# A change to a kernel

A Trainium2 kernel in raw Bass for eight cores. Each change is traced through the code before it is run; then its result is given, and at the end why.

## The inputs

From the reference program:

~~~python
kernel_name = 'mk_adaln_d1_jaxref_r8_8dbf39'
~~~

The reference program's inputs, by name, type and shape, before any split over the cores:

~~~text
L0_attn_x: float32 [8, 512, 128]
L0_attn_in_proj_w: float32 [256, 128]
L0_attn_in_proj_b: float32 [256]
L0_attn_conv_w: float32 [128, 1, 4]
L0_attn_conv_b: float32 [128]
L0_attn_A_log: float32 [128, 32]
L0_attn_B_w: float32 [32, 128]
L0_attn_B_b: float32 [32]
L0_attn_C_w: float32 [32, 128]
L0_attn_C_b: float32 [32]
L0_attn_dt_w: float32 [128, 128]
L0_attn_dt_b: float32 [128]
L0_attn_out_w: float32 [128, 128]
L0_attn_out_b: float32 [128]
L0_attn_ln_g: float32 [128]
L0_attn_ln_beta: float32 [128]
L0_ffn_Wg: float32 [128, 16]
L0_ffn_W1: float32 [16, 128, 256]
L0_ffn_b1: float32 [16, 256]
L0_ffn_W11: float32 [16, 128, 256]
L0_ffn_b11: float32 [16, 256]
L0_ffn_W2: float32 [16, 256, 128]
L0_ffn_b2: float32 [16, 128]
L0_ffn_Ws1: float32 [128, 512]
L0_ffn_bs1: float32 [512]
L0_ffn_Ws11: float32 [128, 512]
L0_ffn_bs11: float32 [512]
L0_ffn_Ws2: float32 [512, 128]
L0_ffn_bs2: float32 [128]
L0_c: float32 [8, 128]
L0_wmod: float32 [128, 768]
~~~

## The kernel

This version passes the check below. Parts that the changes do not touch are left out, as marked.

~~~python
from contextlib import ExitStack
import numpy as np
import concourse.bass as bass
from concourse import mybir
F32 = mybir.dt.float32
F32R = mybir.dt.float32r
ALU = mybir.AluOpType
ACT = mybir.ActivationFunctionType
AX = mybir.AxisListType
CORES = 8
T, D, N = 512, 128, 32
E, H, HS = 16, 256, 512
P = 128
TT = T // P
NB = 2
TB = T // NB
BT = TB // P
CHUNK = 64
KC = TB // CHUNK
DL = P // N
TILES = D // DL
G = 4
UNITS = TILES // G
SHARED = HS // H
NE = SHARED + E
MH = H // P
WE = 2 * H + MH * D + 2 * MH
XPAD, KW = 2, 4
EPS = 1e-5
LIMIT = 10.0
HUGE = 3e38
CONST = dict(ct=P, cols=16, ident=P, win=2 * D, wdt=D, wb=P, wc=P, alog_d=N, restart=TB, wout=D, wg=E,
             lng=D, lnb=D, order=E, ysel=2 * N - DL, sel=N, alog_t=TILES)
IN_B, CONV_W, CONV_B, B_B, C_B, DT_B, OUT_B, BS2 = 0, 2, 6, 7, 8, 9, 10, 11
SIZES = [6, 7, 7, 6, 6]
FIRST = [sum(SIZES[:i]) for i in range(len(SIZES))]
NG = len(SIZES)
GM = max(SIZES)
STEPS = NB * NG
NU = STEPS * KC
HALF = NU // NB
SEG = 2 * CHUNK + 1
BRING = CRING = 3
IRING = 2
SRING = 4
GRING = 4
WE_B1, WE_B11 = WE - 2 * MH, WE - MH
EARLY_W = 0
AHEAD = 3
OWN_HOME, SPLIT0 = 9, 5
NBIAS, LOW = NE * MH, 64
KB = LOW + NBIAS
class Chain:
    def __init__(self, eng, sem):
        self.eng, self.sem, self.n = eng, sem, 0
    def __call__(self, ins):
        ins.then_inc(self.sem, 1)
        self.n += 1
    def wait(self, but=0):
        self.eng.wait_ge(self.sem, self.n - but)
def schedule():
    def share(n, k):
        return range(-(-n * k // KC), -(-n * (k + 1) // KC))
    def sums(u):
        step, k = divmod(u, KC)
        if k < 2 and (step == 0 or step % NG == 0):
            return [("ysum", (step - 1, range(SIZES[-1]), 3, 4))] if step and k == 0 else []
        of = step - 1 if k < 2 else step
        n = SIZES[of % NG]
        out = [("ysum", (of, range(n // 2) if k % 2 == 0 else range(n // 2, n), 2 - k // 2 * 2, 4 - k // 2 * 2))]
        return out + [("ysum", (of, range(n), 2, 3))] * (k == 3 and step % NG == NG - 1)
    def unit(u, beside=(), experts=None, late=(), before_d=(), last=False):
        step, k = divmod(u, KC)
        x = experts
        out = []
        if u < HALF:
            out += [("d", u), ("seed", u)]
        else:
            if x is not None:
                out += [("hid", x)] + [("h11", x + 1)] * (x + 1 < NE)
            out += [("seed", u)]
        if u == 1:
            out += [("ub", 2), ("ub", 3)]
        elif u != 2 and u + 1 < NU:
            out += [("ub", u + 1)]
        if u > 1:
            out += [("prod", 0 if u == 2 else u - 1), ("wc", u)]
        out += sums(u)
        if x is not None and not last:
            out += [("second", x)]
        if u >= HALF:
            out += list(before_d) + [("d", u)]
        ahead = u + (2 if u < HALF - 1 else 1)
        if ahead < NU and u != HALF - 2:
            out += [("exp", ahead)]
        if u == 1:
            out += [("wc", 0), ("wc", 1)]
        out += list(beside)
        if x is not None:
            out += q(x + 2) * (x + 2 < NE) + h1(x + 4) * (x + 4 < NE)
        if k == 0:
            out += [("load_b", step + BRING - 1)] * (BRING <= step + BRING - 1 < STEPS)
        if k == KC - 1:
            out += [("load_c", step + CRING - 1)] * (CRING <= step + CRING - 1 < STEPS)
        if step + 1 < STEPS:
            n = SIZES[(step + 1) % NG]
            out += [("inv", (step + 1, j))
                    for j in (share(n, k) if step else range(AHEAD + (n - AHEAD) * max(k - 1, 0) // (KC - 1) * (k > 0),
                                                             AHEAD + (n - AHEAD) * k // (KC - 1)))]
        out += [("scan", u)]
        if u == 2:
            out += [("prod", 1)]
        if k == KC - 1 and u < HALF:
            out += [("save", u)]
        return out + list(late)
    def h1(x):
        return [("h1", x), ("act1", x)]
    def q(x):
        return [("q", x), ("gate", x)]
    def second_half(x):
        out = [("h11", x + 1)] * (NE + 1 < x + 1 < NB * NE) + [("hid", x)]
        if x + 2 < NB * NE:
            out += h1(x + 2)
        out += [("gate_t", 1)] * (x == NE + SHARED)
        out += [("second", x)] + [("acc_from", 1)] * (x == NE + SHARED) + [("acc", x - 1)] * (x > NE + SHARED)
        return out
    items = [("exp", 0), ("ub", 0), ("steps", 1), ("exp", 1), ("ratios", 0)]
    w = EARLY_W
    for u in range(HALF):
        beside = {0: [("inv", (0, j)) for j in range(SIZES[0])] + [("inv", (1, j)) for j in range(AHEAD)], 4: [("store_rows", 1), ("load_bias", 0)], 6: [("soft", 1)],
                  7: [("sums", 1)], 8: [("mods", 0)], 9: [("guards", 0)], 10: [("bias", 0)], 12: [("brows", 0)],
                  14: [("bias_low", 0)], 16: [("res", 0)]}.get(u, [])
        if u >= 4 and w < NE:
            beside = beside + [("load_w", w)]
            w += 1
        if u % 2 == 0 and 0 <= u // 2 - 5 < SPLIT0:
            beside = beside + [("hi", u // 2 - 5), ("lo", u // 2 - 5)]
        items += unit(u, beside)
    first = [([], [("gate_y", 0), ("mid0", 0)]),
             ([("warm", 6), ("mid1", 0)], [("mid2", 0), ("warm", 6)]),
             ([("mid3", 0), ("logits", 0), ("h1", 0), ("h1", 1)], [("low_h2", 0), ("mid4", 0), ("act1", 0), ("act1", 1)]),
             ([("mid5", 0), ("gate_t", 0)], [("h11", 0)] + q(0) + q(1) + h1(2) + h1(3) + [("gate_rows", 0)])]
    x = 0
    for u in range(HALF, NU):
        v = u - HALF
        weights = [("load_w", w)] if w < NE else []
        w += len(weights)
        if SPLIT0 + v < NE:
            weights = weights + [("hi", SPLIT0 + v), ("lo", SPLIT0 + v)]
        if v < len(first):
            items += unit(u, weights + first[v][0], None, first[v][1], [("norm2", 0)] * (v == 2))
        else:
            items += unit(u, weights, x, last=u == NU - 1)
            x += 1
    items += [("prod", NU - 1)] + sums(NU) + [("gate_y", 1), ("res", 1)]
    rest = [[("hid", y)] + [("h11", y + 1)] * (y + 1 < NE) + [("second", y)] for y in range(x, NE)]
    mids = [[("mid0", 1), ("second", x - 1)], [("mid1", 1)], [("mid2", 1)], [("norm2", 1), ("mid3", 1)]]
    for j, m in enumerate(mids):
        items += m
        if rest:
            items += rest.pop(0)
            if not rest:
                items += [("warm", 6)]
        if j == 3:
            items += [("low_h2", 1)]
    for r in rest:
        items += r
    items += [("h1", NE), ("logits", 1), ("h1", NE + 1), ("h11", NE), ("h11", NE + 1), ("mid4", 1), ("act1", NE), ("act1", NE + 1), ("mid5", 1)]
    for y in range(NE, NB * NE):
        items += second_half(y) + [("fin", 0)] * (y == NE + 1)
    items += [("acc", NB * NE - 1), ("fin", 1)]
    return items
def build(nc, x, consts, wmod, wexp, b2, out):
    items = schedule()
    with ExitStack() as ctx:
        def sb(name, cols, dt=F32, parts=P):
            return ctx.enter_context(nc.sbuf_tensor(name, [parts, cols], dt))
        def bank(name, n=1):
            return ctx.enter_context(nc.psum_tensor(name, [P, 512 * n], F32))
        def sem(name):
            return ctx.enter_context(nc.semaphore(name))
        at, o = {}, 0
        for k, w in CONST.items():
            at[k] = (o, o + w)
            o += w
        loaded = at["ysel"][0]
        cs = sb("cs", loaded)
        def cst(name):
            a, z = at[name]
            return cs[:, a:z]
        def col(i, rows=slice(0, P)):
            return cs[rows, at["cols"][0] + i:at["cols"][0] + i + 1]
        b2_sb = sb("b2_sb", D, F32, E)
        bias_sb = sb("bias_sb", NE * 2 * MH)
        bcols = [sb(f"bcols{i}", KB) for i in range(2)]
        brows = [sb(f"brows{i}", P, F32R) for i in range(2)]
        bsel = sb("bsel", NBIAS, F32R)
        X, sct = sb("X", T), sb("sct", P)
        mc = sb("mc", 8)
        SA, CA, SB, CB, SAB = (mc[:, i:i + 1] for i in range(5))
        gab = sb("gab", 2 * D)
        gg, gbias = sb("gg", D), sb("gbias", D)
        XG, X2 = sb("XG", T), X
        st, mv, ve, rstd, mexp = sb("st", 6 * TT), sb("mv", 2 * TT), sb("ve", TT), sb("rstd", TT), sb("mexp", TT)
        hbT, ZG = sb("hbT", T), sb("ZG", T)
        CC, U = sb("CC", T), sb("U", T)
        kap = sb("kap", NB * KC)
        bcb = sb("bcb", 1)
        absA, negA = sb("absA", N), sb("negA", N)
        R = [sb(f"R{b}", KC * N) for b in range(NB)]
        SC = sb("SC", N)
        DD = [sb(f"DD{i}", GM * SEG) for i in range(2)]
        yg = sb("yg", TB)
        om, X2n = sb("om", TB), sb("X2n", TB)
        h2T = sb("h2T", TB)
        lg, pick1, pick2, rp, ex, gt = (sb(n, BT * E) for n in ("lg", "pick1", "pick2", "rp", "ex", "gt"))
        top, top2, place, gsum, grec = (sb(n, BT) for n in ("top", "top2", "place", "gsum", "grec"))
        gT = [sb(f"gT{b}", TB, F32, E) for b in range(NB)]
        GR = [sb(f"GR{i}", TB)[:, :] for i in range(GRING)]
        acc = sb("acc", TB)
        S = [sb(f"S{i}", MH * TB) for i in range(SRING)]
        HID = [sb(f"HID{i}", MH * TB) for i in range(2)]
        fy = sb("fy", TB)
        y_order = sb("y_order", P)
        h2H, h2L = sb("h2H", TB, F32R), sb("h2L", TB, F32R)
        Bt, Ct, IV = ([sb(f"{name}{i}", GM * TB) for i in range(count)]
                      for name, count in (("Bt", BRING), ("Ct", CRING), ("IV", IRING)))
        W1H = [sb(f"W1H{e}", 2 * H, F32R) for e in range(OWN_HOME)]
        with ExitStack() as early:
            def once(name, cols, parts=P):
                return early.enter_context(nc.sbuf_tensor(name, [parts, cols], F32))
            Wall = once("WE", NE * WE)
            W = [Wall[:, k * WE:(k + 1) * WE] for k in range(NE)]
            wmod_sb, sgn, mag = once("wmod_sb", 6 * D), once("sgn", 2 * D), once("mag", 2 * D)
            Xn, hT, XC = once("Xn", T), once("hT", T), once("XC", T + KW - 1)
            XS, DT, C0, BC = once("XS", T), once("DT", T), once("C0", T), once("BC", T, 2 * N)
        Wlow = sb("WL", NE * WE, F32R)
        W1L = [Wlow[:, e * WE:e * WE + 2 * H] for e in range(NE)]
        W1H = [t[:, :] for t in W1H + [sb(f"W1H{e}", 2 * H, F32R) for e in range(OWN_HOME, NE)]]
        EB = [bank(f"e_{i}", 2) for i in range(2)]
        YSA = bank("y_sum")
        F0 = bank("f0")
        F12 = bank("f12", 2)
        F = [F0, F12[:, 0:512], F12[:, 512:1024]]
        HT_PS, XC_PS, Z_PS = F[0], [F[1], F[2]], YSA
        MOD_PS, MODR_PS, MODC_PS = EB[0][:, 0:512], F[0], F[0][:, 2 * D:2 * D + 2]
        DT_PS = [EB[1][:, 0:TB], YSA[:, 0:TB]]
        BC_PS = [EB[1][:, 512:512 + TB], YSA[:, TB:2 * TB]]
        B0_PS = F[1][:, 0:SIZES[0] * CHUNK]
        XC_PARTS = [slice(0, TB + 2 * KW), slice(TB + 2 * KW, T)]
        O_PS = [F[0], EB[0][:, 0:512]]
        H2_PS = [F[1], EB[1][:, 0:512]]
        LG_PS = [F[2], EB[0][:, 512:1024]]
        GT_PS = [F[2], EB[1][:, 0:512]]
        WARM_PS = F[2][:, 0:TB]
        YACC = [YSA[:, TB:2 * TB], EB[1][:, 512:512 + TB]]
        Y_PS = [EB[0][:, 0:TB], YSA[:, 0:TB]]
        def eb(u):
            return [EB[0], EB[1], F12][u % 3] if u < HALF else EB[u % 2]
        def eb_before(u):
            return u - (3 if u < HALF else 2)
        def h1_bank(x):
            return F[x % 2][:, :]
        def h11_bank(x):
            b, e = divmod(x, NE)
            return [F[2][:, :], EB[0][:, 512:1024]][e % 2 if b else 0]
        BCD = nc.dram_tensor("bc_rows", (NB * 2 * N, TB), F32).ap()
        GD = nc.dram_tensor("gate_rows", (E, TB), F32).ap()
        names = """ld_x ld_ct ld_id ld_c1 ld_c2 ld_m1 ld_m2 dve_own act_own mexp_set d_set xc_set var_ready rstd_ready
            xn_ready xg_done sct_ready mod_ps modr_ps modc_ready hT_ps hT_ready inp_ps xc_ready z_ready
            conv_done xs_ready dt_ps bc_ps dtv_ready dte_ready dtl_ready bc_ready c_ready u_ready kap_ready r_ready
            abs_in abs_ready exp_done inv_done ub_done wc_done d_done prod_done ysum_done yg_done
            o_ps x2_ready xn2_ready h2T_ps h2T_ready lg_ps lg_read lgd_ready ex_ready gt_ready gT_ps gT_ready gd_stored
            h1_ps h11_ps a1_ready sg_ready acc_done b2_ps acc_set q_done hid_done second_done out_ready stored order_ready
            bcols_ready bsel_ready brows_ps bhi_ready brows_ready
            bias_in gab_in modb_ready pool_own b0_ps ub0_done h2H_ready h2L_ready hi_ready lo_ready""".split()
        sems = {n: sem(n) for n in names}
        b_loaded = [sem(f"b_loaded{i}") for i in range(BRING)]
        w_loaded = [sem(f"w_loaded{e}") for e in range(NE)]
        c_loaded = [sem(f"c_loaded{i}") for i in range(CRING)]
        g_loaded = [sem(f"g_loaded{i}") for i in range(GRING)]
        bc_stored = [sem(f"bc_stored{i}") for i in range(NB)]
        def s(name):
            return sems[name]
        def blk(t, b):
            return t[:, b * TB:(b + 1) * TB]
        def tiles(ap, w=D):
            return ap.rearrange("p (j d) -> p j d", d=w)
        def where(u):
            step, k = divmod(u, KC)
            b, g = divmod(step, NG)
            return step, k, b, FIRST[g], SIZES[g]
        def inverses_before(step):
            return sum(SIZES[j % NG] for j in range(step))
        def segs(t, n):
            return t[:, 0:n * SEG].rearrange("p (n e) -> p n e", e=SEG)
        def chunk(t, n, k):
            return t[:, 0:n * TB].rearrange("p (n t) -> p n t", t=TB)[:, :, k * CHUNK:(k + 1) * CHUNK]
        def gate_row(eng, x):
            n = x - SHARED
            if n >= GRING:
                eng.wait_ge(s("sg_ready"), n - GRING + 1)
            eng.dma_start(GR[n % GRING], GD[n:n + 1, :].broadcast_to([P, TB])
                         ).then_inc(g_loaded[n % GRING], 16)
        block = ctx.enter_context(nc.Block())
        @block.sync
        def _(sp):
            def consts_in(a, z, done):
                sp.dma_start(cs[:, a:z], consts[:, a:z]).then_inc(s(done), 16)
            sp.dma_start(X[:, :], x).then_inc(s("ld_x"), 16)
            consts_in(at["ident"][0], at["wdt"][0], "ld_id")
            sp.wait_ge(s("ld_x"), 16)
            consts_in(at["wdt"][0], at["wout"][0], "ld_c1")
            consts_in(at["wout"][0], loaded, "ld_c2")
            sp.dma_start(b2_sb[:, :], b2).then_inc(s("ld_c2"), 16)
            def rows(step, row0, tile):
                b, g = divmod(step, NG)
                n0, n = FIRST[g], SIZES[g]
                r0 = b * 2 * N + row0 + n0
                src = BCD[r0:r0 + n, :].rearrange("n t -> (n t)")
                return sp.dma_start(tile[:, 0:n * TB], src.unsqueeze(0).broadcast_to([P, n * TB]))
            def store_rows(b):
                sp.wait_ge(s("bc_ready"), b + 1)
                sp.dma_start(BCD[b * 2 * N:(b + 1) * 2 * N, :], blk(BC, b)).then_inc(bc_stored[b], 16)
                sp.wait_ge(bc_stored[b], 16)
            def load_w(k):
                sp.dma_start(W[k], wexp[k]).then_inc(w_loaded[k], 16)
# ... lines 328 to 330 left out
            for i in range(BRING):
                rows(i, 0, Bt[i]).then_inc(b_loaded[i], 16)
                rows(i, N, Ct[i]).then_inc(c_loaded[i], 16)
            for what, i in items:
                if what == "load_b":
                    sp.wait_ge(s("d_done"), KC * (i - BRING + 1))
# ... lines 337 to 349 left out
                elif what == "fin":
                    sp.wait_ge(s("out_ready"), i + 1)
                    sp.dma_start(blk(out, i), blk(X2, i)).then_inc(s("stored"), 16)
            sp.wait_ge(s("stored"), 16 * NB)
        @block.gpsimd
        def _(pool):
# ... lines 356 to 367 left out
            def inv_std(n, w):
                pool.wait_ge(s("var_ready"), n + 1)
                gp.tensor_tensor(rstd[:, 0:w], ve[:, 0:w], mexp[:, 0:w], ALU.pow).then_inc(s("rstd_ready"), 1)
            inv_std(0, TT)
            pool.wait_ge(s("ld_id"), 16)
            gp.tensor_copy(y_order[:, :].rearrange("p (g u l) -> p g u l", g=G, l=DL),
                           cst("ident").rearrange("p (u g l) -> p g u l", g=G, l=DL)).then_inc(s("order_ready"), 1)
            gp.tensor_tensor(bsel[:, :], cst("ident")[:, 0:NBIAS], cst("ident")[:, LOW:KB], ALU.add
                             ).then_inc(s("bsel_ready"), 1)
            for what, i in items:
                if what == "ub" and i:
                    step, k, b, n0, n = where(i)
# ... lines 380 to 402 left out
                    own.wait()
                    own(gp.tensor_tensor(gab[:, :], sgn[:, :], mag[:, :], ALU.mult))
                    own.wait()
                    own(gp.tensor_tensor(gg[:, :], gab[:, 0:D], cst("lng"), ALU.mult))
                    own(gp.tensor_tensor(gbias[:, :], gab[:, 0:D], cst("lnb"), ALU.mult))
                elif what == "bias":
                    pool.wait_ge(s("bias_in"), 16)
                    for layer in range(2):
                        for r0 in (0, LOW):
                            gp.tensor_copy(bcols[layer][:, r0:r0 + NBIAS].rearrange("p (e m) -> p e m", m=MH),
                                           bias_sb[:, :].rearrange("p (e b) -> p e b", e=NE)[:, :, layer * MH:(layer + 1) * MH]
                                           ).then_inc(s("bcols_ready"), 1)
                elif what == "mid1":
                    inv_std(1 + 2 * i, BT)
                elif what == "mid2":
                    inv_std(2 + 2 * i, BT)
                elif what == "lo":
                    pool.wait_ge(s("hi_ready"), i + 1)
                    gp.tensor_tensor(W1L[i], W[i][:, 0:2 * H], W1H[i].bitcast(F32), ALU.subtract).then_inc(s("lo_ready"), 1)
                elif what == "gate" and i >= SHARED:
                    n = i - SHARED
                    t = tiles(S[i % SRING][:, :], TB)
                    pool.wait_ge(s("q_done"), i + 1)
                    pool.wait_ge(g_loaded[n % GRING], 16 * (n // GRING + 1))
                    gp.tensor_tensor(t, t, GR[n % GRING].unsqueeze(1).broadcast_to([P, MH, TB]), ALU.mult
                                     ).then_inc(s("sg_ready"), 1)
        @block.tensor
        def _(pe):
            mm, tr = nc.tensor.matmul, nc.tensor.transpose
            ident = cst("ident")
            pe.wait_ge(s("sct_ready"), 1)
            pe.wait_ge(s("ld_m1"), 16)
            for m in range(2):
                last = mm(MOD_PS[:, m:m + 1], wmod_sb[:, m * D:(m + 1) * D], sct[:, 0:1], start=True, stop=True)
            last.then_inc(s("mod_ps"), 1)
            pe.wait_ge(s("ld_id"), 16)
            for j in range(TT):
                pe.wait_ge(s("xn_ready"), j + 1)
                tr(HT_PS[:, j * P:(j + 1) * P], Xn[:, j * P:(j + 1) * P], ident).then_inc(s("hT_ps"), 1)
            for n, r in enumerate(XC_PARTS):
                pe.wait_ge(s("hT_ready"), n + 1)
                mm(XC_PS[n][:, r], cst("win")[:, 0:D], hT[:, r], start=True, stop=True).then_inc(s("inp_ps"), 1)
            mm(Z_PS[:, :], cst("win")[:, D:2 * D], hT[:, :], start=True, stop=True).then_inc(s("inp_ps"), 1)
            pe.wait_ge(s("ld_c1"), 16)
            def steps(b):
                pe.wait_ge(s("xs_ready"), b + 1)
                if b:
                    pe.wait_ge(s("z_ready"), 1)
                cols = blk(XS, b)
                mm(BC_PS[b][0:N, :], cst("wb")[:, 0:N], cols, start=True, stop=True)
                mm(BC_PS[b][N:2 * N, :], cst("wc")[:, 0:N], cols, start=True, stop=True).then_inc(s("bc_ps"), 1)
                mm(DT_PS[b], cst("wdt"), cols, start=True, stop=True).then_inc(s("dt_ps"), 1)
            steps(0)
            pe.wait_ge(s("xc_ready"), 2)
            n = SIZES[0]
            mm(B0_PS, col(B_B).broadcast_to([P, P]), ident[:, 0:n].unsqueeze(2).broadcast_to([P, n, CHUNK]), start=True,
               stop=False, skip_group_check=True)
            for j in range(n):
                last = mm(B0_PS[:, j * CHUNK:(j + 1) * CHUNK], cst("wb")[:, j:j + 1].broadcast_to([P, P]), XS[:, 0:CHUNK],
                          start=False, stop=j == n - 1, skip_group_check=True)
            last.then_inc(s("b0_ps"), 1)
            steps(1)
            pe.wait_ge(s("ld_m2"), 16)
            pe.wait_ge(s("hT_ready"), 3)
            for m, src in enumerate((3, 4)):
                mm(MODC_PS[:, m:m + 1], wmod_sb[:, src * D:(src + 1) * D], sct[:, 0:1], start=True, stop=True)
            for m, src in enumerate((2, 5)):
                last = mm(MODR_PS[:, m * D:(m + 1) * D], sct[:, :], wmod_sb[:, src * D:(src + 1) * D], start=True, stop=True)
            last.then_inc(s("modr_ps"), 1)
            pe.wait_ge(s("order_ready"), 1)
            def y_sum(step, states, cols, first):
                for j in states:
                    last = mm(YSA[:, cols], y_order[:, :],
                              Ct[step % CRING][:, j * TB + cols.start:j * TB + cols.stop],
                              start=first and j == 0, stop=False, skip_group_check=True)
                return last
            def first_layer(dst, x, c0):
                b, e = divmod(x, NE)
                to = [dst[:, m * TB:(m + 1) * TB] for m in range(MH)]
                part = [slice(c0 + m * P, c0 + (m + 1) * P) for m in range(MH)]
                pe.wait_ge(s("lo_ready"), e + 1)
                if b == 0:
                    for m in range(MH):
                        mm(to[m], brows[1 if c0 else 0][0:KB, :], bsel[0:KB, e * MH + m:e * MH + m + 1].broadcast_to([KB, TB]),
                           start=m == 0, stop=False, skip_group_check=True)
                for m in range(MH):
                    mm(to[m], W1H[e][:, part[m]], h2H[:, :], start=b > 0 and m == 0, stop=False, skip_group_check=True)
                    mm(to[m], W1L[e][:, part[m]], h2H[:, :], start=False, stop=False, skip_group_check=True)
                if e == 0 and c0 == 0:
                    pe.wait_ge(s("h2L_ready"), b + 1)
                for m in range(MH):
                    last = mm(to[m], W1H[e][:, part[m]], h2L[:, :], start=False, stop=m == MH - 1, skip_group_check=True)
                return last
            def second(x):
                b, e = divmod(x, NE)
                if e == 0:
                    for j in range(BT):
                        mm(YACC[b][:, j * D:(j + 1) * D], col(BS2).broadcast_to([P, P]), ident, start=b > 0 and j == 0,
                           stop=False, skip_group_check=True)
                if e == SHARED:
                    pe.wait_ge(s("gT_ready"), b + 1)
                    for j in range(BT):
                        last = mm(YACC[b][:, j * D:(j + 1) * D], gT[b][:, j * P:(j + 1) * P], b2_sb[:, :], start=False,
                                  stop=b > 0 and j == BT - 1, skip_group_check=True)
                    last.then_inc(s("b2_ps"), 1)
                alone = b > 0 and e >= SHARED
                to = Y_PS[e % 2] if alone else YACC[b]
                if alone and e < SHARED + 2:
                    pe.wait_ge(s("out_ready"), 1)
                elif alone:
                    pe.wait_ge(s("acc_done"), BT * (e - SHARED - 1))
                pe.wait_ge(s("hid_done"), x + 1)
                for m in range(MH):
                    for j in range(BT):
                        last = mm(to[:, j * D:(j + 1) * D], HID[x % 2][:, m * TB + j * P:m * TB + (j + 1) * P],
                                  W[e][:, 2 * H + m * D:2 * H + (m + 1) * D], start=alone and m == 0 and j == 0,
                                  stop=(alone or e == NE - 1) and m == MH - 1, skip_group_check=True)
                last.then_inc(s("second_done"), 1)
            for what, i in items:
                if what == "ysum":
                    step, states, k0, k1 = i
                    pe.wait_ge(s("prod_done"), KC * step + k1)
                    new = step % NG == 0 and k0 == 0
                    if step == 0 and new:
                        pe.wait_ge(s("dtv_ready"), 2)
                        pe.wait_ge(s("bc_ready"), 2)
                    elif new:
                        pe.wait_ge(s("yg_done"), 1)
                    last = y_sum(step, states, slice(k0 * CHUNK, k1 * CHUNK), new)
                    if k1 == KC and states[-1] == SIZES[step % NG] - 1:
                        last.then_inc(s("ysum_done"), 1)
                elif what == "res":
                    if i == 0:
                        pe.wait_ge(s("brows_ready"), 2)
                    else:
                        pe.wait_ge(s("prod_done"), NU - 1)
                    for j in range(BT):
                        cols = slice(j * P, (j + 1) * P)
                        mm(O_PS[i][:, cols], blk(hbT, i)[:, cols], ident, start=j == 0, stop=False, skip_group_check=True)
                elif what == "mid0":
                    pe.wait_ge(s("yg_done"), i + 1)
                    if i == 0:
                        pe.wait_ge(s("ld_c2"), 32)
                    for j in range(BT):
                        cols = slice(j * P, (j + 1) * P)
                        last = mm(O_PS[i][:, cols], yg[:, cols], cst("wout"), start=False, stop=j == BT - 1, skip_group_check=True)
                    last.then_inc(s("o_ps"), 1)
                elif what == "mid3":
                    pe.wait_ge(s("xn2_ready"), i + 1)
                    for j in range(BT):
                        cols = slice(j * P, (j + 1) * P)
                        last = tr(H2_PS[i][:, cols], X2n[:, cols], ident)
                    last.then_inc(s("h2T_ps"), 1)
                    if i:
                        for _ in range(4):
                            mm(WARM_PS, ident, blk(hbT, 1), start=True, stop=True)
                elif what == "logits":
                    pe.wait_ge(s("h2T_ready"), i + 1)
                    for j in range(BT):
                        last = mm(LG_PS[i][:, j * E:(j + 1) * E], h2T[:, j * P:(j + 1) * P], cst("wg"),
                                  start=True, stop=True)
                    last.then_inc(s("lg_ps"), 1)
                elif what == "gate_t":
                    pe.wait_ge(s("gt_ready"), i + 1)
                    for j in range(BT):
                        last = tr(GT_PS[i][0:E, TB + j * P:TB + (j + 1) * P], gt[:, j * E:(j + 1) * E], ident)
                    last.then_inc(s("gT_ps"), 1)
                elif what == "brows":
                    pe.wait_ge(s("bcols_ready"), 6)
                    pe.wait_ge(s("modb_ready"), 2)
                    for layer in range(2):
                        last = tr(F[0][0:KB, layer * P:(layer + 1) * P], bcols[layer][:, :], ident)
                    last.then_inc(s("brows_ps"), 1)
                elif what == "h1":
                    if i == 0:
                        pe.wait_ge(s("brows_ready"), 2)
                        pe.wait_ge(s("bsel_ready"), 1)
                    pe.wait_ge(s("h2H_ready"), i // NE + 1)
                    if 2 <= i < NE + 2:
                        pe.wait_ge(s("q_done"), min(i - 1, NE))
                    elif i >= 2:
                        pe.wait_ge(s("a1_ready"), i - 1)
                    first_layer(h1_bank(i), i, 0).then_inc(s("h1_ps"), 1)
                elif what == "h11":
                    if i == 0:
                        pe.wait_ge(s("gT_ready"), 1)
                    elif i <= NE:
                        pe.wait_ge(s("hid_done"), i)
                    else:
                        if i == NE + 1:
                            pe.wait_ge(s("lg_read"), NB)
                        pe.wait_ge(s("hid_done"), i - 1)
                    first_layer(h11_bank(i), i, H).then_inc(s("h11_ps"), 1)
                elif what == "second":
                    second(i)
                elif what == "warm":
                    for _ in range(i):
                        mm(WARM_PS, ident, blk(hbT, 1), start=True, stop=True)
        @block.scalar
        def _(act):
            A = nc.scalar.activation
            own = Chain(act, s("act_own"))
            a, z = at["ct"][0], at["ident"][0]
            act.dma_start(cs[:, a:z], consts[:, a:z]).then_inc(s("ld_ct"), 16)
            act.dma_start(wmod_sb[:, 0:2 * D], wmod[:, 0:2 * D]).then_inc(s("ld_m1"), 16)
            act.dma_start(wmod_sb[:, 2 * D:], wmod[:, 2 * D:]).then_inc(s("ld_m2"), 16)
            nc.scalar.preload_act_table_set("silu_and_others")
            act.wait_ge(s("ld_ct"), 16)
            A(sct[:, :], cst("ct"), ACT.Silu).then_inc(s("sct_ready"), 1)
            act.wait_ge(s("hT_ps"), TT)
            act.wait_ge(s("modc_ready"), 1)
            for r in XC_PARTS:
                A(hT[:, r], HT_PS[:, r], ACT.Identity, scale=CA, bias=SA).then_inc(s("hT_ready"), 1)
            act.wait_ge(s("xc_set"), 1)
            for n, r in enumerate(XC_PARTS):
                act.wait_ge(s("inp_ps"), n + 1)
                A(XC[:, XPAD + r.start:XPAD + r.stop], XC_PS[n][:, r], ACT.Identity, bias=col(IN_B)).then_inc(s("xc_ready"), 1)
            A(hbT[:, :], HT_PS[:, :], ACT.Identity, scale=CA, bias=SAB).then_inc(s("hT_ready"), 1)
            def xs(b):
                act.wait_ge(s("conv_done"), b + 1)
                A(blk(XS, b), blk(XS, b), ACT.Silu).then_inc(s("xs_ready"), 1)
            def soft(b):
                act.wait_ge(s("dtv_ready"), b + 1)
                A(blk(DT, b), blk(DT, b), ACT.Exp).then_inc(s("dte_ready"), 1)
                act.wait_ge(s("dte_ready"), b + 1)
                A(blk(DT, b), blk(DT, b), ACT.Ln, bias=1.0).then_inc(s("dtl_ready"), 1)
            def ratios(b):
                act.wait_ge(s("kap_ready"), b + 1)
                for k in range(0 if b else 1, KC):
                    last = A(R[b][:, k * N:(k + 1) * N], absA[:, :], ACT.Exp, scale=kap[:, b * KC + k:b * KC + k + 1])
                last.then_inc(s("r_ready"), 1)
            xs(0)
            act.wait_ge(s("inp_ps"), 3)
            A(ZG[:, :], Z_PS[:, :], ACT.Silu, bias=col(IN_B + 1)).then_inc(s("z_ready"), 1)
            xs(1)
            nc.scalar.preload_act_table_set("natural_log_exp_and_others")
            act.wait_ge(s("abs_in"), 1)
            own(A(absA[:, :], absA[:, :], ACT.Exp))
            soft(0)
            own.wait()
            own(A(negA[:, :], absA[:, :], ACT.Identity, scale=-1.0))
            own.wait()
            for what, i in items:
                if what == "exp":
                    step, k, b, n0, n = where(i)
                    if i == 2:
                        act.wait_ge(s("ub0_done"), 1)
                    elif i > 2:
                        act.wait_ge(s("prod_done"), eb_before(i) + 1)
                    act.wait_ge(s("c_ready"), b + 1)
                    c = CC[:, b * TB + k * CHUNK:b * TB + (k + 1) * CHUNK].unsqueeze(2).broadcast_to([P, CHUNK, 2])
                    for j in range(n):
                        last = A(eb(i)[:, j * SEG + 1:(j + 1) * SEG].rearrange("p (t w) -> p t w", w=2), c, ACT.Exp,
                                 scale=absA[:, n0 + j:n0 + j + 1])
                    last.then_inc(s("exp_done"), 1)
                elif what == "ratios":
                    ratios(0)
                elif what == "inv":
                    step, j = i
                    b, g = divmod(step, NG)
                    if step >= IRING:
                        act.wait_ge(s("wc_done"), KC * (step - IRING + 1))
                    act.wait_ge(s("c_ready"), b + 1)
                    A(IV[step % IRING][:, j * TB:(j + 1) * TB], blk(CC, b), ACT.Exp,
                      scale=negA[:, FIRST[g] + j:FIRST[g] + j + 1]).then_inc(s("inv_done"), 1)
                elif what == "soft":
                    soft(i)
                elif what == "mods":
                    act.wait_ge(s("modr_ps"), 1)
                    A(gab[:, :], MODR_PS[:, 0:2 * D], ACT.Identity).then_inc(s("gab_in"), 1)
                    A(mag[:, :], MODR_PS[:, 0:2 * D], ACT.Abs).then_inc(s("gab_in"), 1)
                    A(SB, MODC_PS[:, 0:1], ACT.Identity).then_inc(s("modb_ready"), 1)
                    A(CB, MODC_PS[:, 1:2], ACT.Identity, bias=1.0).then_inc(s("modb_ready"), 1)
                elif what == "sums":
                    ratios(i)
                elif what == "mid0" and i == 0:
                    nc.scalar.preload_act_table_set("exp_and_others")
                elif what == "mid3":
                    act.wait_ge(s("modb_ready"), 2)
                    act.wait_ge(s("h2T_ps"), i + 1)
                    if i:
                        act.wait_ge(s("h11_ps"), NE)
                        A(h2H[:, :], H2_PS[i][:, 0:TB], ACT.Identity, scale=CB, bias=SB).then_inc(s("h2H_ready"), 1)
                        act.wait_ge(s("lg_ps"), i)
                        act.wait_ge(s("h2L_ready"), i)
                    A(h2T[:, :], H2_PS[i][:, 0:TB], ACT.Identity, scale=CB, bias=SB).then_inc(s("h2T_ready"), 1)
                    if i == 0:
                        A(h2H[:, :], H2_PS[i][:, 0:TB], ACT.Identity, scale=CB, bias=SB).then_inc(s("h2H_ready"), 1)
                elif what == "hi":
                    act.wait_ge(w_loaded[i], 16)
                    if i == OWN_HOME:
                        act.wait_ge(s("u_ready"), NB)
                        act.wait_ge(s("kap_ready"), NB)
                        act.wait_ge(s("xg_done"), 1)
                        act.wait_ge(bc_stored[1], 16)
                    nc.scalar.copy(W1H[i], W[i][:, 0:2 * H]).then_inc(s("hi_ready"), 1)
                elif what == "mid4":
                    act.wait_ge(s("lgd_ready"), i + 1)
                    A(ex[:, :], rp[:, :], ACT.Exp).then_inc(s("ex_ready"), 1)
                    if i:
                        nc.scalar.preload_act_table_set("silu_and_others")
                elif what == "gate_rows":
                    act.wait_ge(s("gd_stored"), 16)
                    for e in range(SHARED, SHARED + GRING):
                        gate_row(act, e)
                elif what == "gate_t":
                    act.wait_ge(s("gT_ps"), i + 1)
                    nc.scalar.copy(gT[i][:, :], GT_PS[i][0:E, TB:2 * TB]).then_inc(s("gT_ready"), 1)
                    if i == 0:
                        act.wait_ge(s("gT_ready"), 1)
                        act.dma_start(GD[:, :], gT[0][:, :]).then_inc(s("gd_stored"), 16)
# ... lines 714 to 734 left out
        def _(dve):
            V = nc.vector
            own = Chain(dve, s("dve_own"))
            def stats(src, n, w):
                for j in range(w):
                    own(V.bn_stats(st[:, 6 * j:6 * j + 6], src[:, j * P:(j + 1) * P]))
                own.wait()
                for j in range(w):
                    own(V.bn_aggr(mv[:, 2 * j:2 * j + 2], st[:, 6 * j:6 * j + 6]))
                own.wait()
                V.tensor_scalar(ve[:, 0:w], mv[:, 1:2 * w:2], EPS, None, ALU.add).then_inc(s("var_ready"), 1)
# ... lines 746 to 762 left out
            def conv(b):
                y = blk(XS, b)
                def tap(k):
                    return XC[:, b * TB + k:b * TB + k + TB]
                own(V.tensor_scalar(y, tap(0), col(CONV_W), col(CONV_B), ALU.mult, ALU.add))
                for k in range(1, KW):
                    own.wait()
                    ins = V.scalar_tensor_tensor(out=y, in0=tap(k), scalar=col(CONV_W + k), in1=y,
                                                 op0=ALU.mult, op1=ALU.add)
                    if k < KW - 1:
                        own(ins)
                ins.then_inc(s("conv_done"), 1)
            def steps(b):
                dve.wait_ge(s("bc_ps"), b + 1)
                if b:
                    dve.wait_ge(s("dt_ps"), b + 1)
                V.tensor_scalar(blk(BC, b), BC_PS[b][0:2 * N, :], bcb[0:2 * N, :], None, ALU.add
                                ).then_inc(s("bc_ready"), 1)
                dve.wait_ge(s("dt_ps"), b + 1)
                V.tensor_scalar(blk(DT, b), DT_PS[b], col(DT_B), 0.0, ALU.add, ALU.min
                                ).then_inc(s("dtv_ready"), 1)
            def sums(b):
                dt, c, c0, m = blk(DT, b), blk(CC, b), blk(C0, b), CHUNK // 2 - 1
                dve.wait_ge(s("dtl_ready"), b + 1)
                own(V.tensor_scalar(dt, dt, 0.001, 0.2, ALU.max, ALU.min))
                own.wait()
                own(V.tensor_tensor_scan(c0, cst("restart"), dt, 0.0, ALU.mult, ALU.add))
                own.wait()
                c, c0 = (v.rearrange("p (k t) -> p k t", k=KC) for v in (c, c0))
                V.tensor_tensor(c, c0, c0[:, :, m:m + 1].broadcast_to([P, KC, CHUNK]), ALU.subtract
                                ).then_inc(s("c_ready"), 1)
                V.scalar_tensor_tensor(out=blk(U, b), in0=dt, scalar=-1.0 / LIMIT, in1=blk(XS, b),
                                       op0=ALU.mult, op1=ALU.mult).then_inc(s("u_ready"), 1)
                dve.wait_ge(s("c_ready"), b + 1)
                ka = kap[:, b * KC:(b + 1) * KC]
                if b:
                    own(V.scalar_tensor_tensor(out=ka[:, 0:1], in0=CC[:, b * TB - 1:b * TB], scalar=-1.0,
                                               in1=c0[:, 0:1, m], op0=ALU.mult, op1=ALU.subtract))
                V.scalar_tensor_tensor(out=ka[:, 1:KC], in0=c[:, 0:KC - 1, CHUNK - 1], scalar=-1.0,
                                       in1=c0[:, 1:KC, m], op0=ALU.mult, op1=ALU.subtract).then_inc(s("kap_ready"), 1)
# ... lines 803 to 808 left out
            def e3(ap):
                return ap.rearrange("p (j e) -> p j e", e=E)
            def over_e(ap):
                return ap.unsqueeze(2).broadcast_to([P, BT, E])
            def largest(best, src):
                own(V.tensor_reduce(best, e3(src), AX.X, ALU.max))
                own.wait()
            def first_largest(best, src, pick):
                own(V.tensor_tensor(e3(pick), e3(src), over_e(best), ALU.is_equal))
                own.wait()
                own(V.tensor_tensor(e3(pick), e3(pick), cst("order").unsqueeze(1).broadcast_to([P, BT, E]), ALU.mult))
                own.wait()
                own(V.tensor_reduce(place[:, :], e3(pick), AX.X, ALU.max))
                own.wait()
                own(V.tensor_tensor(e3(pick), e3(pick), over_e(place[:, :]), ALU.is_equal))
                own.wait()
            for what, i in items:
                if what == "ub" and i == 0:
                    dve.wait_ge(s("d_set"), 4)
# ... lines 828 to 881 left out
                elif what == "gate_y":
                    dve.wait_ge(s("ysum_done"), NG * (i + 1))
                    V.scalar_tensor_tensor(out=yg[:, :], in0=YSA[:, 0:TB], scalar=LIMIT, in1=blk(ZG, i),
                                           op0=ALU.mult, op1=ALU.mult).then_inc(s("yg_done"), 1)
                elif what == "mid1":
# ... lines 887 to 893 left out
                elif what == "mid2":
# ... lines 895 to 901 left out
                    own.wait()
                    stats(blk(X2, i), 2 + 2 * i, BT)
                elif what == "norm2":
                    dve.wait_ge(s("rstd_ready"), 3 + 2 * i)
# ... lines 906 to 933 left out
                elif what == "q":
                    dve.wait_ge(s("a1_ready"), i + 1)
                    V.scalar_tensor_tensor(out=S[i % SRING][:, :], in0=S[i % SRING][:, :], scalar=1.0, in1=h1_bank(i),
                                           op0=ALU.add, op1=ALU.mult).then_inc(s("q_done"), 1)
                elif what == "hid":
                    b, e = divmod(i, NE)
                    if i >= 2:
# ... lines 941 to 977 left out
                elif what == "fin":
# ... lines 979 to 984 left out
                    own.wait()
                    V.tensor_tensor(blk(X2, i), fy[:, :], blk(X2, i), ALU.add).then_inc(s("out_ready"), 1)
def kernel(**inputs):
    import concourse.bacc as bacc
    from concourse.bass_utils import run_bass_kernel_spmd
    arrays, shared = lay_out(inputs)
    nc = bacc.Bacc("TRN2", target_bir_lowering=False, num_devices=CORES)
    program(nc, {**arrays[0], **shared})
    r = run_bass_kernel_spmd(nc, [{**a, **shared} for a in arrays], core_ids=list(range(CORES)))
    ys = [r.results[c]["out_0"].reshape(P, TT, D).transpose(1, 0, 2).reshape(T, D) for c in range(CORES)]
    return np.stack(ys)
def program(nc, arrays):
    aps = {k: nc.dram_tensor(k, v.shape, mybir.dt.from_np(v.dtype), kind="ExternalInput").ap()
           for k, v in arrays.items()}
    out = nc.dram_tensor("out_0", (P, T), F32, kind="ExternalOutput").ap()
    build(nc, aps["in_x"], aps["in_consts"], aps["in_wmod"], aps["in_wexp"], aps["in_b2"], out)
def lay_out(inputs):
    g = {k: np.asarray(v) for k, v in inputs.items()}
    def a(name):
        return g["L0_attn_" + name]
    def f(name):
        return g["L0_ffn_" + name]
    def row(v):
        return np.broadcast_to(v[None, :], (P, v.shape[0]))
    def hidden_cols(v):
        return v.reshape(MH, P).T
# ... lines 1011 to 1014 left out
    cols[:, B_B] = np.tile(a("B_b"), DL)
    cols[:, C_B] = np.tile(a("C_b"), DL)
# ... lines 1017 to 1034 left out
    for c in range(CORES):
        parts = dict(
            win=np.concatenate([win[:, 0:D], win[:, D:][:, y_rows]], axis=1), wdt=a("dt_w").T, wb=np.tile(a("B_w").T, (1, DL)), wc=np.tile(a("C_w").T, (1, DL)),
            wout=a("out_w").T[y_rows], wg=f("Wg"), ident=np.eye(P, dtype=np.float32), ct=np.tile(g["L0_c"][c][:, None], (1, P)),
            alog_d=a("A_log"), alog_t=alog_t, cols=cols, lng=row(a("ln_g")), lnb=row(a("ln_beta")), ysel=ysel,
            order=row(np.arange(E, 0, -1).astype(np.float32)), restart=row(restart),
            sel=np.tile(np.eye(N, dtype=np.float32), (P // N, 1)))
# ... lines 1042 to 1046 left out
~~~

## The check

Each version is built for the chip and then run in the instruction-level simulator with its race detector on. The run must end, and the outputs must be finite and agree with the reference within bounds. A version can fail by a data race, a semaphore race, a deadlock, NaN or inf, wrong values, a read of memory that it has not written, or a refusal by the build. The simulator fills memory that was never written with NaN and refuses most reads of bytes that still belong to an earlier tile.

## Change 1, to the kernel above

~~~diff
--- before.py
+++ after.py
@@ -48,6 +48,7 @@
 EARLY_W = 0
 AHEAD = 3
 OWN_HOME, SPLIT0 = 9, 5
+LATER = 2
 NBIAS, LOW = NE * MH, 64
 KB = LOW + NBIAS
 class Chain:
@@ -149,11 +150,14 @@
             weights = weights + [("hi", SPLIT0 + v), ("lo", SPLIT0 + v)]
         if v < len(first):
             items += unit(u, weights + first[v][0], None, first[v][1], [("norm2", 0)] * (v == 2))
+        elif v < len(first) + LATER:
+            items += unit(u, weights)
         else:
             items += unit(u, weights, x, last=u == NU - 1)
             x += 1
     items += [("prod", NU - 1)] + sums(NU) + [("gate_y", 1), ("res", 1)]
-    rest = [[("hid", y)] + [("h11", y + 1)] * (y + 1 < NE) + [("second", y)] for y in range(x, NE)]
+    rest = [[("hid", y)] + [("h11", y + 1)] * (y + 1 < NE) + [("second", y)] + q(y + 2) * (y + 2 < NE)
+            + h1(y + 4) * (y + 4 < NE) for y in range(x, NE)]
     mids = [[("mid0", 1), ("second", x - 1)], [("mid1", 1)], [("mid2", 1)], [("norm2", 1), ("mid3", 1)]]
     for j, m in enumerate(mids):
         items += m
~~~

### Trace

1. The diff, hunk by hunk.
- Hunk 1 adds `LATER = 2`, a host-side constant.
- Hunk 2a gives units v=4 and v=5 `unit(u, weights)` with no expert, so experts 0.. start at v=6. It touches the order of `hid`, `h11`, `second`, `q`, `gate`, `h1`, `act1`, and so PSUM F[0..2], S, HID and GR.
- Hunk 2b extends `rest` with `q(y + 2)` and `h1(y + 4)`. Through `rest.pop(0)` in the `mids` loop it also shifts what lies between `mid0`..`mid3` of block 1. No buffer or semaphore is added.

2. Counts. SHARED=2, E=16, NE=18, KC=4, NU=40, HALF=20, and `first` has 4 entries. Before, v=4..19 gave x=0..15 and `rest` held y=16,17. Now v=6..19 gives x=0..13, x ends at 14, and `rest` holds y=14,15,16,17. The last unit (x=13, last) omits `second(13)`, and `("second", x - 1)` in `mids[0]` supplies it. The unit emits q(15), gate(15), h1(17), act1(17). `rest` adds q(16), q(17); y+4 is 18 or more, so no h1. Every expert item of block 0 appears exactly once.

3. Does the delay starve the weights? At unit v, `hi`/`lo` index 5+v is emitted. h1(x+4) now sits at v=x+6, where lo has reached x+11. h1(17) is at v=19, and lo(17) was emitted at v=12. `pe.wait_ge(s("lo_ready"), e + 1)` closes it.

4. Is there a deadlock in the q/h1 chain? h1(17) waits for `min(i - 1, NE)` = 16 q's, that is q(0..15). q(15) precedes h1(17) in unit x=13's `q(x + 2)`, then `h1(x + 4)`. h1(18) waits for 17 and h1(19) for 18; q(16) and q(17) come in entries y=14 and 15, well ahead. S has four slots, so act1(17) uses slot 1 after expert 13. The `act1` waits and the later `gate_row` calls are in lines left out, so they are not judged.

5. The tail order, written out:
- j=0: mid0, second 13, hid 14, h11 15, second 14, q/gate 16.
- j=1: mid1, hid 15, h11 16, second 15, q/gate 17.
- j=2: mid2, hid 16, h11 17, second 16.
- j=3: norm2, mid3, hid 17, second 17, warm 6, low_h2.

Before, y=16 and y=17 were both gone by j=1, so hid(17) and second(17) preceded mid3.

6. Does scalar's mid3 overwrite h2H too soon? It has `act.wait_ge(s("h11_ps"), NE)` before the h2H write. That is 18 increments, and h11(17) is issued by the tensor queue in j=2, before its own mid3. The wait can be met and covers the first-layer readers.

7. What does PE write in mid3? For i=1, after the two transposes, `for _ in range(4): mm(WARM_PS, ident, blk(hbT, 1), start=True, stop=True)` runs. `WARM_PS = F[2][:, 0:TB]` is columns 0..255 of F[2]. `h11_bank(17)` has b=0, so it returns `F[2][:, :]`, written by h11(17) in j=2. Is that product consumed before the warm matmuls?

8. The consumer is `hid` in the vector stream. Its body is partly left out, but the release protocol is printed: h11(i) waits `hid_done` >= i before refilling F[2], so hid(i-1) is the one that frees the bank. Here hid(17) comes after norm2 and mid3 in the vector items. The PE side's only wait in mid3 is `pe.wait_ge(s("xn2_ready"), i + 1)`, met by the block-1 normalisation, which the list puts before hid(17). Nothing on that path implies hid(17). Its `hid_done` increment is waited for only in second(17), which PE reaches after the warm matmuls.

9. Could an earlier wait cover it? PE's last `hid_done` wait before mid3 is second(16): 17, meaning hid(16). That leaves hid(17) free. The write to F[2] and vector's read of it are therefore unordered: PE overwrites 256 columns of the expert-17 product while vector may be reading them or has not yet read them. Under the Trainium skill's PSUM page, a TensorE write and a VectorE read of one bank and quadrant at the same time is also a collision. The overwrite would spoil expert 17's values too.

10. The other `warm 6` follows second(17), which waits for hid_done 18, so it is safe. For YSA, gate_y(1) reads columns 0..255 while second writes 256..511; second(13) follows mid0's `yg_done` wait, which orders them. O_PS[1] and H2_PS[1] lie in EB banks that the deferred first layers of block 0 do not touch.

11. Weighing: counts, weights and the semaphore chain close. The warm matmuls in mid3 against hid(17) on F[2] do not, on any schedule, since no edge exists. Wrong numbers for expert 17 would be a consequence; the race detector should report first. The forecast is a data race on PSUM F[2].

Verdict before the run: it fails with a data race (chance of passing: 4 in 100).

### Result

The version failed with a data race.

~~~text
PsumBankConflict: PSUM bank conflict (core 0): DVE READ(f12) and the earlier PE WRITE(f12) both use PSUM bank 7, partitions 0-31, and nothing orders them: the earlier instruction is PE instruction #560 and engine DVE is only synchronized with PE instructions through #550.
Prior Instruction I-1254 :  PE Matmult out=[dt.float32@f12_set+512:[[1024, 128], [1, 256]]] in=[dt.float32@hbT_set+256:[[512, 128], [1, 256]], dt.float32@cs_set+144:[[1616, 128], [1, 128]]] start_tensor_calc=True stop_tensor_calc=True tile_size=(128, 128) tile_position=(0, 0) 
Current Instruction I-3218 : DVE TensorScalarPtr wait:S[sg_ready]>=16 out=[dt.float32@HID1_set:[[512, 128], [1, 512]]] in=[dt.float32@f12_set+512:[[1024, 128], [1, 512]], 0.5, dt.float32@S1_set:[[512, 128], [1, 512]]] op0=AluOpType.mult reverse0=False op1=AluOpType.mult reverse1=False apply_transpose=False is_tensor_scalar_addr=False is_scalar_tensor_tensor=True is_tensor_tensor_scan=False negate_second_output=False  update:S[hid_done]++1
~~~

## Trying a fix

Steps 7 to 9 found this: the DVE read with `hid_done` is hid(17), the PE write at f12+512 is a `WARM_PS` matmul of mid3(1), and PSUM bank 7 is `F[2]`. A repair must make those warm matmuls wait for the eighteenth `hid_done`.

~~~diff
--- before.py
+++ after.py
@@ -559,4 +559,5 @@
                     last.then_inc(s("h2T_ps"), 1)
                     if i:
+                        pe.wait_ge(s("hid_done"), NE)
                         for _ in range(4):
                             mm(WARM_PS, ident, blk(hbT, 1), start=True, stop=True)
~~~

The wait puts every block-1 warm write after hid(17) has read `F[2]`. It should not deadlock: h11(17), second(15) and the transposes precede it on PE, q(17) precedes mid2 on vector, and second(17) waits for the same count just after. The later `warm 6` follows that wait too. The remaining risk is a left-out wait, or a second fault in the stretched tail that this one hid. Chance of passing: 86 in 100.

The patched version passed the check.

The run confirms that, with the wait, the check finds no fault and no deadlock, left-out lines included; the patched version was not run on a chip. It cures the fault, because expert 17's read now comes before the overwrite. It gives up the overlap of the four warm-up matmuls with `hid` 17. "A repair must make those warm matmuls wait" is too strong: leaving them out would also remove this race, since their products are scratch. That alternative was not run.

## Why change 1 failed

Where another engine reads a PSUM bank, PE may overwrite the same quadrants of it only after waits that prove that read done, directly or through other engines, even when the products written are scratch. A count of 17 in `second(16)` proves only `hid` 16.

Before the change `rest` held 16 and 17, so `second(17)` made PE wait for `hid_done` 18 before `mid3`. A chip can be harmed: the overwrite can destroy expert 17's product, and the Trainium skill's PSUM page gives a collision error and wrong data (not run).

The trace in hindsight. The forecast was right. Steps 5, 7 and 9 decide it, and they hold.

Step 8 has one false phrase: `hid_done` of expert 17 "is waited for only in second(17)". `h11(18)` also waits for `hid_done` 18 through `elif i <= NE`, and `h11(19)` through the `else` with `i - 1`. All of these waits come after the warm matmuls, so the finding stands.

Step 8 also rested on a left-out `hid` body; the message now prints that instruction's bank, `sg_ready` wait and update. The `act1` waits of step 4 remain unseen, though the patched version passed with them.

To carry over. When work is deferred past a later phase, list the scratch writes of that phase, such as warm-up matmuls into a shared PSUM bank, and check that PE still waits for the last reader of that bank before them.
